# Deeper software pipeline for the attention output: two-bank divide, doubled even_out, reordered back-transposes, and the waits around them

A Trainium2 kernel in raw Bass, reviewed for correctness before it was run.

## The reference

~~~python
import numpy as np
import jax
import jax.numpy as jnp
def _softmax(x, axis=-1):
    return jax.nn.softmax(x, axis=axis)
def _gelu(x):
    return jax.nn.gelu(x, approximate=True)
def _silu(x):
    return jax.nn.silu(x)
def _sigmoid(x):
    return jax.nn.sigmoid(x)
def _layernorm(x, axis=-1, eps=1e-05):
    m = jnp.mean(x, axis=axis, keepdims=True)
    v = jnp.var(x, axis=axis, keepdims=True)
    return (x - m) / jnp.sqrt(v + eps)
def _scatter_add(tgt, idx, src, axis=0):
    return tgt.at[idx].add(src)
def _segment_sum(src, seg, n):
    return jax.ops.segment_sum(src, seg, n)
kernel_name = 'mk_conv_preact_d1_conv_nchw256_r2_e9e849'
def setup_inputs(seed: int=0):
    np.random.seed(seed)
    _w = jnp.asarray
    def _rec_inputs():
        import jax
        import jax.numpy as jnp
        _gk = jax.random.key(seed)
        x = -8.268e-05 + 0.9999 * jax.random.normal(jax.random.fold_in(_gk, 1), (4, 128, 112, 112), jnp.float32)
        return x
    x = _rec_inputs()
    def _L0_conv_setup():
        import jax, jax.numpy as jnp
        import numpy as np
        WS = 7
        HEADS = 8
        SHIFT = WS // 2
        key = jax.random.key(seed)
        k1, k2, k3 = jax.random.split(key, 3)
        B, C, H, W = (4, 128, 112, 112)
        x = jax.random.normal(k1, (B, C, H, W), dtype=jnp.float32)
        w_qkv = jax.random.normal(k2, (3 * C, C), dtype=jnp.float32) * (1.0 / np.sqrt(C))
        b_qkv = jax.random.normal(k3, (3 * C,), dtype=jnp.float32) * 0.02
        return {'x': x, 'w_qkv': w_qkv, 'b_qkv': b_qkv}
    _L0_conv_all = _L0_conv_setup()
    _L0_conv_in = {k: v for k, v in _L0_conv_all.items() if k in ('w_qkv', 'b_qkv')}
    del _L0_conv_all
    return {'x': x, 'L0_conv_w_qkv': _L0_conv_in['w_qkv'], 'L0_conv_b_qkv': _L0_conv_in['b_qkv']}
def reference(x, L0_conv_w_qkv, L0_conv_b_qkv):
    import jax
    import jax.numpy as jnp
    def _L0_conv_ref(x, w_qkv, b_qkv):
        import jax, jax.numpy as jnp
        import numpy as np
        WS = 7
        HEADS = 8
        SHIFT = WS // 2
        B, C, H, W = x.shape
        hd = C // HEADS
        Hn, Wn = (H // WS, W // WS)
        xs = jnp.roll(x, (-SHIFT, -SHIFT), axis=(-2, -1))
        qkv = jnp.einsum('bchw,oc->bohw', xs, w_qkv) + b_qkv[None, :, None, None]
        w = qkv.reshape(B, 3, HEADS, hd, Hn, WS, Wn, WS)
        w = jnp.transpose(w, (1, 0, 4, 6, 2, 5, 7, 3))
        w = w.reshape(3, B, Hn, Wn, HEADS, WS * WS, hd)
        q, k, v = (w[0], w[1], w[2])
        scale = 1.0 / np.sqrt(hd)
        scores = jnp.einsum('bxyhqd,bxyhkd->bxyhqk', q, k) * scale
        attn = jax.nn.softmax(scores, axis=-1)
        out = jnp.einsum('bxyhqk,bxyhkd->bxyhqd', attn, v)
        out = out.reshape(B, Hn, Wn, HEADS, WS, WS, hd)
        out = jnp.transpose(out, (0, 3, 6, 1, 4, 2, 5))
        out = out.reshape(B, C, H, W)
        out = jnp.roll(out, (SHIFT, SHIFT), axis=(-2, -1))
        return out
    def _gn(v, G=32, eps=1e-05):
        B_, C_, H_, W_ = v.shape
        g = v.reshape(B_, G, C_ // G, H_, W_)
        m = jnp.mean(g, axis=(2, 3, 4), keepdims=True)
        s = jnp.var(g, axis=(2, 3, 4), keepdims=True)
        return ((g - m) / jnp.sqrt(s + eps)).reshape(v.shape)
    def _ln_c(v, eps=1e-06):
        m = jnp.mean(v, axis=1, keepdims=True)
        s = jnp.var(v, axis=1, keepdims=True)
        return (v - m) / jnp.sqrt(s + eps)
    def _ln_t(v, eps=1e-05):
        m = jnp.mean(v, axis=-1, keepdims=True)
        s = jnp.var(v, axis=-1, keepdims=True)
        return (v - m) / jnp.sqrt(s + eps)
    def _to_tokens(v):
        B_, C_, H_, W_ = v.shape
        return v.reshape(B_, C_, H_ * W_).transpose(0, 2, 1)
    def _from_tokens(t, like):
        B_, C_, H_, W_ = like.shape
        return t.transpose(0, 2, 1).reshape(B_, C_, H_, W_)
    x = x + _L0_conv_ref(_gn(x), L0_conv_w_qkv, L0_conv_b_qkv)
    return x
_drawn_inputs = setup_inputs
def setup_inputs(seed=0):
    import zlib
    import numpy as np
    out = dict(_drawn_inputs(seed))
    spreads = {}
    factors = {}
    for name, (base, spread) in spreads.items():
        noise = np.random.default_rng([zlib.crc32(name.encode()), seed]).standard_normal(out[name].shape)
        drawn = base * np.exp(spread * noise) if base else spread * noise
        out[name] = jnp.asarray(drawn.astype(out[name].dtype))
    for name, factor in factors.items():
        out[name] = (out[name] * factor).astype(out[name].dtype)
    return out
~~~

## The kernel before

This version passed the check below.

~~~python
import numpy as np
import concourse.bass as bass
from concourse import mybir
from contextlib import ExitStack
B, C, H, W = 4, 128, 112, 112
WS, SHIFT, HEADS, GN_GROUPS = 7, 3, 8, 32
HD = C // HEADS
PER = C // GN_GROUPS
EPS = 1e-5
TOK = WS * WS
BANDS = H // WS
NW = W // WS
GW = NW // 2
GT = GW * TOK
PAIRS = GW // 2
HP = HEADS // 2
PC = 2 * HD
ROWS2 = 2 * TOK
PITCH = 64
KROWS = PITCH + TOK
BAND = WS * W
SLOTS = 2 * BANDS
GROUPS = B * BANDS * 2
STAT = 448
CHUNKS = H * W // STAT
Q_LEN = GW * ROWS2
Q_PAD = 128 - ROWS2
NEWTON = 4
AGG = 14 + 4 * NEWTON
X_SCALE, W_SCALE = 8.0, 256.0
QK_SCALE = 1.0 / 16
def window_attention(nc, x, w_qkv, b_qkv, out):
    f32, f16, i32 = mybir.dt.float32, mybir.dt.float16, mybir.dt.int32
    ALU, ACT, AX = mybir.AluOpType, mybir.ActivationFunctionType, mybir.AxisListType
    x_v = x.rearrange("b c h w -> b c (h w)")
    out_v = out.rearrange("b c h w -> b c (h w)")
    ctx = ExitStack()
    with ctx:
        def sb(name, shape, dt=f32):
            return ctx.enter_context(nc.sbuf_tensor(name, shape, dt))
        def sem(name):
            return ctx.enter_context(nc.semaphore(name))
        image = sb("image", [C, SLOTS * BAND])
        xn = sb("xn", [C, GW, TOK])
        xn_hi, xn_lo = sb("xn_hi", [C, 2, GW, PITCH], f16), sb("xn_lo", [C, 2, GW, PITCH], f16)
        k32 = sb("k32", [C, GT])
        q32 = sb("q32", [C, GW, 2, TOK])
        k_hi, k_lo = sb("k_hi", [C, 2, GT], f16), sb("k_lo", [C, 2, GT], f16)
        q_hi, q_lo = sb("q_hi", [C, 2, Q_LEN + Q_PAD], f16), sb("q_lo", [C, 2, Q_LEN + Q_PAD], f16)
        row_max = sb("row_max", [ROWS2, 2, 2, GW])
        shifted = sb("shifted", [ROWS2, 2, 2, GW, TOK])
        probs = sb("probs", [ROWS2, 2, HP, GW, PITCH])
        probs_t = sb("probs_t", [KROWS, 2, HP, ROWS2])
        v_rows = sb("v_rows", [KROWS, 2, PAIRS, HP, 2, PC + 1])
        inv_sum = sb("inv_sum", [ROWS2, 2, HP * 2])
        mixed = sb("mixed", [ROWS2, PAIRS, 2, HP, PC])
        even_out = sb("even_out", [C, GW // 2, TOK])
        both_out = sb("both_out", [C, 2, GW, TOK])
        stage = sb("stage", [C, 2 * BAND])
        w_nat = sb("w_nat", [C, 3, C])
        w_t = sb("w_t", [C, 3, C])
        w_hi, w_lo = sb("w_hi", [C, 3, C], f16), sb("w_lo", [C, 3, C], f16)
        bias = sb("bias", [C, 3])
        ident = sb("ident", [C, C])
        head_of = sb("head_of", [C, HEADS])
        even_odd = sb("even_odd", [C, 2])
        size = sb("size", [C, 3])
        size_b = sb("size_b", [C, 3])
        size_all = sb("size_all", [C, 3])
        fit = sb("fit", [C, 3])
        qk_fit = sb("qk_fit", [C, 2])
        q_scale, q_bias = sb("q_scale", [C, 2]), sb("q_bias", [C, 2])
        v_scale = sb("v_scale", [C, 2])
        k_bias = sb("k_bias", [C, 1])
        exp_scale = sb("exp_scale", [C, 1])
        stats = sb("stats", [C, CHUNKS, 6])
        mean_blk, var_blk = sb("mean_blk", [C, 32]), sb("var_blk", [C, 32])
        mean_row, var_row = sb("mean_row", [C, 32]), sb("var_row", [C, 32])
        work_a, work_b = sb("work_a", [C, 32]), sb("work_b", [C, 32])
        g_mean, g_var, rs, rs_t = (sb(n, [C, 8]) for n in ("g_mean", "g_var", "rs", "rs_t"))
        half_bits = sb("half_bits", [C, 8], i32)
        agg = sb("agg", [C, 2])
        mean_c, rstd_c = sb("mean_c", [C, 32]), sb("rstd_c", [C, 32])
        psum = ctx.enter_context(nc.psum_tensor("psum", [128, 8, 512], f32))
        S_BANKS, T_BANKS, PV_BANKS = slice(0, 2), (3, 2), (4, 5)
        K_BANK, Q_BANK, V_BANK, BACK_BANKS = 2, 6, 7, (6, 7)
        loaded0 = [sem(f"loaded_first_{n}") for n in range(4)]
        loaded = [None] + [sem(f"loaded_image_{b}") for b in range(1, B)]
        w_loaded, stored = sem("w_loaded"), sem("stored")
        consts, sized, w_transposed, ready = (sem(n) for n in ("consts", "sized", "w_transposed", "ready"))
        pool_chain, dve_chain, agg_chain = sem("pool_chain"), sem("dve_chain"), sem("agg_chain")
        stats_done, waited, waited_sp = sem("stats_done"), sem("waited"), sem("waited_sp")
        x_high, x_split = sem("x_high"), sem("x_split")
        xn_ready, q_mm, k_mm, v_mm = sem("xn_ready"), sem("q_mm"), sem("k_mm"), sem("v_mm")
        q_evac, k_evac, v_evac = sem("q_evac"), sem("k_evac"), sem("v_evac")
        k_high, q_high, k_split, q_split = sem("k_high"), sem("q_high"), sem("k_split"), sem("q_split")
        s_mm = [sem("s_mm_0"), sem("s_mm_1")]
        max_done = [sem("max_done_0"), sem("max_done_1")]
        sub_done = [sem("sub_done_0"), sem("sub_done_1")]
        exp_done = [sem("exp_done_0"), sem("exp_done_1")]
        pt_mm, pt_evac, pv_mm = sem("pt_mm"), sem("pt_evac"), sem("pv_mm")
        inv_done, norm_done = sem("inv_done"), sem("norm_done")
        back_mm, even_done, both_done, add_done = sem("back_mm"), sem("even_done"), sem("both_done"), sem("add_done")
        def wait(engine, semaphore, count):
            if not isinstance(count, int) or count > 0:
                engine.wait_ge(semaphore, count)
        def in_windows(flat, first, n):
            rows = flat.rearrange("p (r c) -> p r c", c=W)[:, :, first:first + n * WS]
            return rows.rearrange("p r (w c) -> p w r c", c=WS)
        def pieces(half):
            if half == 0:
                return [(0, GW, 0, WS, SHIFT)]
            first = SHIFT + GW * WS
            return [(0, GW - 1, 0, WS, first), (GW - 1, 1, 0, WS - SHIFT, W - (WS - SHIFT)), (GW - 1, 1, WS - SHIFT, SHIFT, 0)]
        def token_view(tokens, piece):
            w0, n, c0, nc_, _ = piece
            return tokens[:, w0:w0 + n, :].rearrange("p w (r c) -> p w r c", c=WS)[:, :, :, c0:c0 + nc_]
        def pixel_view(flat, piece):
            w0, n, c0, nc_, first = piece
            if n > 1:
                return in_windows(flat, first, n)
            rows = flat.rearrange("p (r c) -> p r c", c=W)[:, :, first:first + nc_]
            return rows.rearrange("p r (w c) -> p w r c", c=nc_)
        block = ctx.enter_context(nc.Block())
        @block.sync
        def _(sp):
            sp.dma_start(w_nat[:, :, :], w_qkv.rearrange("(j o) c -> o j c", j=3)).then_inc(w_loaded, 16)
            sp.dma_start(bias[:, :], b_qkv.rearrange("(j o) -> o j", j=3), allow_slow_non_contiguous=True).then_inc(w_loaded, 16)
            def load_rows(b, row, n, semaphore, slot_row):
                sp.dma_start(image[:, slot_row * W:(slot_row + n) * W],
                             x_v[b, :, row * W:(row + n) * W]).then_inc(semaphore, 16)
            quarter = H // 4
            for n in range(3):
                load_rows(0, n * quarter + SHIFT, quarter, loaded0[n], n * quarter)
            load_rows(0, 3 * quarter + SHIFT, quarter - SHIFT, loaded0[3], 3 * quarter)
            load_rows(0, 0, SHIFT, loaded0[3], H - SHIFT)
            load_rows(1, SHIFT, H - SHIFT, loaded[1], H)
            load_rows(1, 0, SHIFT, loaded[1], 2 * H - SHIFT)
            def store_band(b, y):
                t = b * BANDS + y
                sp.wait_ge(add_done, 2 * t + 2)
                sp.sem_inc(waited_sp, 1)
                at = (y & 1) * BAND
                top = (WS - SHIFT) * W
                src = stage[:, bass.ds(at, BAND)]
                sp.dma_start(out_v[bass.ds(b, 1), :, bass.ds((y * WS + SHIFT) * W, top)].rearrange("b c n -> c (b n)"),
                             src[:, 0:top]).then_inc(stored, 16)
                sp.dma_start(out_v[bass.ds(b, 1), :, bass.ds(((y + 1) & (BANDS - 1)) * BAND, BAND - top)]
                             .rearrange("b c n -> c (b n)"), src[:, top:BAND]).then_inc(stored, 16)
            def load_band(b_static, y):
                at = (b_static % 2) * BANDS * BAND + y * BAND
                top = (WS - SHIFT) * W
                slot = image[:, bass.ds(at, BAND)]
                sp.dma_start(slot[:, 0:top], x_v[b_static, :, bass.ds((y * WS + SHIFT) * W, top)]).then_inc(loaded[b_static], 16)
                sp.dma_start(slot[:, top:BAND], x_v[b_static, :, bass.ds(((y + 1) & (BANDS - 1)) * BAND, BAND - top)]
                             ).then_inc(loaded[b_static], 16)
            def wait_stored(b, y):
                sp.wait_ge(stored, 32 * (b * BANDS + y) + 32)
                sp.sem_inc(waited_sp, 1)
            for b in range(2):
                with sp.Fori(0, BANDS) as y:
                    store_band(b, y)
                    load_band(b + 2, y)
                    sp.wait_ge(loaded[b + 2], 32 * y + 32)
                    wait_stored(b, y)
            with sp.Fori(2, B) as b:
                with sp.Fori(0, BANDS) as y:
                    store_band(b, y)
                    wait_stored(b, y)
        @block.gpsimd
        def _(pool):
            nc.gpsimd.memset(ident[:, :], 0.0).then_inc(pool_chain, 1)
            nc.gpsimd.memset(head_of[:, :], 1.0).then_inc(pool_chain, 1)
            pool.wait_ge(pool_chain, 2)
            nc.gpsimd.affine_select(out=ident[:, :], in_=ident[:, :], compare_op=ALU.not_equal, fill=1.0, base=0,
                                    pattern=[[-1, C]], channel_multiplier=1).then_inc(consts, 1)
            nc.gpsimd.affine_select(out=head_of[:, :], in_=head_of[:, :], compare_op=ALU.is_ge, fill=0.0, base=0,
                                    pattern=[[-HD, HEADS]], channel_multiplier=1).then_inc(pool_chain, 1)
            pool.wait_ge(pool_chain, 3)
            nc.gpsimd.affine_select(out=head_of[:, :], in_=head_of[:, :], compare_op=ALU.is_ge, fill=0.0, base=HD - 1,
                                    pattern=[[HD, HEADS]], channel_multiplier=-1).then_inc(consts, 1)
            nc.gpsimd.memset(probs[:, :, :, :, TOK:PITCH], 0.0).then_inc(consts, 1)
            nc.gpsimd.memset(q_hi[:, :, Q_LEN:], 0.0).then_inc(consts, 1)
            nc.gpsimd.memset(q_lo[:, :, Q_LEN:], 0.0).then_inc(consts, 1)
            nc.gpsimd.memset(v_rows[:, :, :, :, :, :], 0.0).then_inc(pool_chain, 1)
            pool.wait_ge(pool_chain, 4)
            nc.gpsimd.memset(v_rows[0:TOK, :, :, :, 0, PC:PC + 1], 1.0).then_inc(consts, 1)
            nc.gpsimd.memset(v_rows[PITCH:KROWS, :, :, :, 1, PC:PC + 1], 1.0).then_inc(consts, 1)
            pool.wait_ge(sized, 1)
            pool.wait_ge(consts, 7)
            nc.gpsimd.partition_all_reduce(size_all[:, :], size[:, :], C, bass.bass_isa.ReduceOp.max).then_inc(consts, 1)
            def split_x(g, par):
                wait(pool, v_mm, g - 1)
                pool.wait_ge(xn_ready, g + 1)
                pool.sem_inc(waited, 1)
                nc.gpsimd.tensor_scalar(xn_hi[:, par, :, 0:TOK], xn[:, :, :], 1.0, 0.0, ALU.mult, ALU.add).then_inc(x_high, 1)
                pool.wait_ge(x_high, g + 1)
                nc.gpsimd.tensor_tensor(xn_lo[:, par, :, 0:TOK], xn[:, :, :], xn_hi[:, par, :, 0:TOK],
                                        ALU.subtract).then_inc(x_split, 1)
            def split(g, par):
                pool.wait_ge(k_evac, g + 1)
                wait(pool, s_mm[1], g - 1)
                pool.sem_inc(waited, 1)
                nc.gpsimd.tensor_scalar(k_hi[:, par, :], k32[:, :], 1.0, 0.0, ALU.mult, ALU.add).then_inc(k_high, 1)
                pool.wait_ge(k_high, g + 1)
                nc.gpsimd.tensor_tensor(k_lo[:, par, :], k32[:, :], k_hi[:, par, :], ALU.subtract).then_inc(k_split, 1)
                pool.wait_ge(q_evac, g + 1)
                q_flat = q32[:, :, :, :].rearrange("p w e q -> p (w e q)")
                pool.sem_inc(waited, 1)
                nc.gpsimd.tensor_scalar(q_hi[:, par, 0:Q_LEN], q_flat, 1.0, 0.0, ALU.mult, ALU.add).then_inc(q_high, 1)
                pool.wait_ge(q_high, g + 1)
                nc.gpsimd.tensor_tensor(q_lo[:, par, 0:Q_LEN], q_flat, q_hi[:, par, 0:Q_LEN], ALU.subtract).then_inc(q_split, 1)
            def add_image(g, t, half):
                pool.wait_ge(both_done, 2 * g + 2)
                if half == 0:
                    wait(pool, stored, 32 * (t - 1))
                at, st = (t & (SLOTS - 1)) * BAND, (t & 1) * BAND
                for piece in pieces(half):
                    last = nc.gpsimd.tensor_tensor(pixel_view(stage[:, bass.ds(st, BAND)], piece), token_view(both_out[:, half], piece),
                                                   pixel_view(image[:, bass.ds(at, BAND)], piece), ALU.add)
                last.then_inc(add_done, 1)
            split_x(0, 0)
            split_x(1, 1)
            split(0, 0)
            split(1, 1)
            split_x(2, 0)
            split(2, 0)
            split_x(3, 1)
            def two_steps(i):
                split(2 * i + 3, 1)
                split_x(2 * i + 4, 0)
                add_image(2 * i, i, 0)
                split(2 * i + 4, 0)
                split_x(2 * i + 5, 1)
                add_image(2 * i + 1, i, 1)
            two_steps(0)
            two_steps(1)
            with pool.Fori(2, GROUPS // 2 - 2) as i:
                two_steps(i)
            split(GROUPS - 1, 1)
            for g in range(GROUPS - 4, GROUPS):
                add_image(g, g // 2, g % 2)
        @block.scalar
        def _(act):
            act.wait_ge(ready, 1)
            def evac_qk(g):
                act.wait_ge(k_mm, g + 1)
                wait(act, k_split, g)
                nc.scalar.activation(k32[:, :], psum[:, K_BANK, 0:GT], ACT.Identity, bias=k_bias[:, 0:1],
                                     scale=QK_SCALE).then_inc(k_evac, 1)
                act.wait_ge(q_mm, g + 1)
                wait(act, q_split, g)
                q = psum[:, Q_BANK, 0:GT].rearrange("p (w q) -> p w q", q=TOK)
                for e in range(2):
                    last = nc.scalar.activation(q32[:, :, e, :], q, ACT.Identity, bias=q_bias[:, e:e + 1],
                                                scale=q_scale[:, e:e + 1])
                last.then_inc(q_evac, 1)
            def evac_probs_t(c, p):
                act.wait_ge(pt_mm, 4 * c + p + 1)
                wait(act, pv_mm, 4 * c + p - 1)
                nc.scalar.copy(probs_t[:, p % 2, :, :], psum[0:KROWS, T_BANKS[p % 2], 0:HP * ROWS2]
                               .rearrange("p (h q) -> p h q", h=HP)).then_inc(pt_evac, 1)
            def evac_v(g, par):
                act.wait_ge(v_mm, g + 1)
                wait(act, pv_mm, 4 * (g - 1))
                v = psum[:, V_BANK, :].rearrange("p (a h d) -> p a h d", a=PAIRS, h=HP)
                nc.scalar.copy(v_rows[0:TOK, par, :, :, 0, 0:PC], v[0:TOK])
                nc.scalar.copy(v_rows[PITCH:KROWS, par, :, :, 1, 0:PC], v[PITCH:KROWS]).then_inc(v_evac, 1)
            def exp(g, par, j):
                act.wait_ge(sub_done[j], g + 1)
                wait(act, pt_mm, 4 * (g - 1))
                nc.scalar.activation(probs[:, par, 2 * j:2 * j + 2, :, 0:TOK], shifted[:, j, :, :, :], ACT.Exp,
                                     scale=exp_scale[0:ROWS2, 0:1]).then_inc(exp_done[j], 1)
            def evac_back(c, n):
                act.wait_ge(back_mm, 2 * c + n + 1)
                wait(act, both_done, 2 * c + n)
                back = psum[:, BACK_BANKS[n], 0:GW // 2 * ROWS2].rearrange("p (w e q) -> p w e q", e=2, q=TOK)
                nc.scalar.activation(even_out[:, :, :], back[:, :, 0, :], ACT.Identity, bias=bias[:, 2:3],
                                     scale=v_scale[:, 0:1]).then_inc(even_done, 1)
            def step(g, par, ahead=True, behind=2):
                if behind >= 2:
                    evac_back(g - 2, 1)
                if ahead:
                    evac_qk(g + 1)
                if behind:
                    evac_probs_t(g - 1, 0)
                    evac_probs_t(g - 1, 1)
                evac_v(g, par)
                exp(g, par, 0)
                if behind:
                    evac_probs_t(g - 1, 2)
                    evac_probs_t(g - 1, 3)
                exp(g, par, 1)
                if behind:
                    evac_back(g - 1, 0)
            evac_qk(0)
            step(0, 0, behind=0)
            step(1, 1, behind=1)
            step(2, 0)
            with act.Fori(1, GROUPS // 2 - 1) as i:
                step(2 * i + 1, 1)
                step(2 * i + 2, 0)
            step(GROUPS - 1, 1, ahead=False)
            evac_back(GROUPS - 2, 1)
            for p in range(PAIRS):
                evac_probs_t(GROUPS - 1, p)
            evac_back(GROUPS - 1, 0)
            evac_back(GROUPS - 1, 1)
        @block.vector
        def _(dve):
            chained = [0]
            def chain(instruction):
                chained[0] += 1
                instruction.then_inc(dve_chain, 1)
                dve.wait_ge(dve_chain, chained[0])
            chain(nc.vector.memset(mean_blk[:, :], 0.0))
            chain(nc.vector.memset(var_blk[:, :], 0.0))
            chain(nc.vector.memset(xn_hi[:, :, :, TOK:PITCH], 0.0))
            chain(nc.vector.memset(xn_lo[:, :, :, TOK:PITCH], 0.0))
            dve.wait_ge(w_loaded, 32)
            chain(nc.vector.tensor_reduce(size[:, :], w_nat[:, :, :], AX.X, ALU.add, apply_absolute_value=True))
            chain(nc.vector.tensor_reduce(size_b[:, :], bias[:, :].rearrange("p (j o) -> p j o", o=1), AX.X, ALU.add,
                                          apply_absolute_value=True))
            nc.vector.tensor_tensor(size[:, :], size[:, :], size_b[:, :], ALU.add).then_inc(sized, 1)
            dve.wait_ge(consts, 8)
            chain(nc.vector.tensor_reduce(even_odd[:, :], head_of[:, :].rearrange("p (h e) -> p e h", e=2), AX.X, ALU.add))
            chain(nc.vector.tensor_scalar(size_all[:, :], size_all[:, :], 1e-12, 1.0 / W_SCALE, ALU.max, ALU.mult))
            chain(nc.vector.reciprocal(fit[:, :], size_all[:, :]))
            chain(nc.vector.tensor_scalar(qk_fit[:, :], fit[:, 0:2], X_SCALE * QK_SCALE, None, ALU.mult))
            chain(nc.vector.tensor_scalar(q_scale[:, :], even_odd[:, :], QK_SCALE, None, ALU.mult))
            chain(nc.vector.tensor_scalar(q_bias[:, :], even_odd[:, :], bias[:, 0:1], qk_fit[:, 0:1], ALU.mult, ALU.mult))
            chain(nc.vector.tensor_scalar(k_bias[:, :], qk_fit[:, 1:2], bias[:, 1:2], None, ALU.mult))
            chain(nc.vector.tensor_scalar(v_scale[:, :], even_odd[:, :], size_all[:, 2:3], 1.0 / X_SCALE, ALU.mult, ALU.mult))
            chain(nc.vector.tensor_scalar(exp_scale[:, :], size_all[:, 0:1], size_all[:, 1:2], None, ALU.mult))
            chain(nc.vector.tensor_scalar(exp_scale[:, :], exp_scale[:, :], float(HD) ** -0.5 / (X_SCALE * QK_SCALE) ** 2, None,
                                          ALU.mult))
            dve.wait_ge(w_transposed, 1)
            for n in range(3):
                chain(nc.vector.tensor_scalar(w_t[:, n, :], psum[:, Q_BANK, n * C:(n + 1) * C], fit[:, n:n + 1], None, ALU.mult))
            chain(nc.vector.tensor_copy(w_hi[:, :, :], w_t[:, :, :]))
            nc.vector.tensor_tensor(w_lo[:, :, :], w_t[:, :, :], w_hi[:, :, :], ALU.subtract).then_inc(ready, 1)
            def take_stats(at, chunk):
                nc.vector.bn_stats(stats[:, bass.ds(chunk, 1), :].rearrange("p o s -> p (o s)"),
                                   image[:, bass.ds(at, STAT)]).then_inc(stats_done, 1)
            def aggregate(b):
                links = [0]
                def link(instruction):
                    links[0] += 1
                    instruction.then_inc(agg_chain, 1)
                    dve.wait_ge(agg_chain, b * AGG + links[0])
                def grouped(rows):
                    return rows[:, :].rearrange("p (g c) -> p g c", c=PER)
                dve.wait_ge(stats_done, CHUNKS * (b + 1))
                link(nc.vector.bn_aggr(agg[:, :], stats[:, :, :].rearrange("p n s -> p (n s)")))
                nc.vector.tensor_copy(mean_blk[:, 0:1], agg[:, 0:1])
                link(nc.vector.tensor_copy(var_blk[:, 0:1], agg[:, 1:2]))
                nc.vector.transpose(mean_row[:, :], mean_blk[:, :])
                link(nc.vector.transpose(var_row[:, :], var_blk[:, :]))
                link(nc.vector.tensor_reduce(g_mean[:, :], grouped(mean_row), AX.X, ALU.add))
                link(nc.vector.tensor_scalar(g_mean[:, :], g_mean[:, :], 1.0 / PER, None, ALU.mult))
                link(nc.vector.tensor_tensor(grouped(work_a), grouped(mean_row),
                                             g_mean[:, :, None].broadcast_to([C, 8, PER]), ALU.subtract))
                link(nc.vector.tensor_tensor(work_b[:, :], work_a[:, :], work_a[:, :], ALU.mult))
                link(nc.vector.tensor_tensor(work_a[:, :], work_b[:, :], var_row[:, :], ALU.add))
                link(nc.vector.tensor_reduce(g_var[:, :], grouped(work_a), AX.X, ALU.add))
                link(nc.vector.tensor_scalar(g_var[:, :], g_var[:, :], 1.0 / PER, EPS, ALU.mult, ALU.add))
                link(nc.vector.tensor_scalar(half_bits[:, :], g_var[:, :].bitcast(i32), 1, None, ALU.logical_shift_right))
                link(nc.vector.tensor_scalar(rs[:, :].bitcast(i32), half_bits[:, :], -1.0, float(0x5F3759DF), ALU.mult, ALU.add))
                for _ in range(NEWTON):
                    link(nc.vector.tensor_tensor(rs_t[:, :], rs[:, :], rs[:, :], ALU.mult))
                    link(nc.vector.tensor_tensor(rs_t[:, :], rs_t[:, :], g_var[:, :], ALU.mult))
                    link(nc.vector.tensor_scalar(rs_t[:, :], rs_t[:, :], -0.5, 1.5, ALU.mult, ALU.add))
                    link(nc.vector.tensor_tensor(rs[:, :], rs[:, :], rs_t[:, :], ALU.mult))
                nc.vector.tensor_copy(grouped(mean_row), g_mean[:, :, None].broadcast_to([C, 8, PER]))
                link(nc.vector.tensor_scalar(grouped(var_row), rs[:, :, None].broadcast_to([C, 8, PER]), X_SCALE, None, ALU.mult))
                nc.vector.transpose(mean_c[:, :], mean_row[:, :])
                link(nc.vector.transpose(rstd_c[:, :], var_row[:, :]))
                assert links[0] == AGG
            def normalise(g, t, half):
                wait(dve, x_split, g)
                at = (t & (SLOTS - 1)) * BAND
                for piece in pieces(half):
                    last = nc.vector.tensor_scalar(token_view(xn, piece),
                                                   pixel_view(image[:, bass.ds(at, BAND)], piece),
                                                   mean_c[:, 0:1], rstd_c[:, 0:1], ALU.subtract, ALU.mult)
                last.then_inc(xn_ready, 1)
            def maximum(g, j):
                dve.wait_ge(s_mm[j], g + 1)
                nc.vector.tensor_reduce(row_max[:, j, :, :], psum[0:ROWS2, S_BANKS, 0:GT]
                                        .rearrange("p h (w k) -> p h w k", k=TOK), AX.X, ALU.max).then_inc(max_done[j], 1)
            def subtract(g, j):
                dve.wait_ge(max_done[j], g + 1)
                wait(dve, exp_done[j], g)
                nc.vector.tensor_tensor(shifted[:, j, :, :, :], psum[0:ROWS2, S_BANKS, 0:GT]
                                        .rearrange("p h (w k) -> p h w k", k=TOK),
                                        row_max[:, j, :, :, None].broadcast_to([ROWS2, 2, GW, TOK]),
                                        ALU.subtract).then_inc(sub_done[j], 1)
            def divide(c, p):
                rows = psum[0:ROWS2, PV_BANKS[p % 2], 0:HP * 2 * (PC + 1)].rearrange("p (n d) -> p n d", d=PC + 1)
                dve.wait_ge(pv_mm, 4 * c + p + 1)
                nc.vector.reciprocal(inv_sum[:, p % 2, :], rows[:, :, PC]).then_inc(inv_done, 1)
                dve.wait_ge(inv_done, 4 * c + p + 1)
                wait(dve, back_mm, 2 * (c - 1) + p // 2 + 1)
                nc.vector.tensor_tensor(mixed[:, p, :, :, :].rearrange("p w h d -> p (w h) d"), rows[:, :, 0:PC],
                                        inv_sum[:, p % 2, :, None].broadcast_to([ROWS2, HP * 2, PC]), ALU.mult).then_inc(norm_done, 1)
            def join(c, par, n):
                dve.wait_ge(even_done, 2 * c + n + 1)
                wait(dve, add_done, c - 1)
                back = psum[:, BACK_BANKS[n], 0:GW // 2 * ROWS2].rearrange("p (w e q) -> p w e q", e=2, q=TOK)
                nc.vector.scalar_tensor_tensor(both_out[:, par, GW // 2 * n:GW // 2 * (n + 1), :], back[:, :, 1, :],
                                               v_scale[:, 1:2], even_out[:, :, :], ALU.mult, ALU.add).then_inc(both_done, 1)
            def step(g, t2, par, chunk=None, image_at=None, ahead=True, behind=2):
                maximum(g, 0)
                if behind >= 2:
                    join(g - 2, par, 1)
                subtract(g, 0)
                if chunk is not None:
                    take_stats(image_at + chunk * STAT, chunk)
                if ahead:
                    normalise(g + 2, t2, par)
                maximum(g, 1)
                if behind:
                    divide(g - 1, 0)
                subtract(g, 1)
                if behind:
                    for p in range(1, PAIRS):
                        divide(g - 1, p)
                    join(g - 1, 1 - par, 0)
            def two_steps(i, chunk=None, image_at=None, new_image=None):
                step(2 * i + 1, i + 1, 1, chunk, image_at)
                if new_image is not None:
                    aggregate(new_image)
                step(2 * i + 2, i + 2, 0, None if chunk is None else chunk + 1, image_at)
            for n in range(4):
                dve.wait_ge(loaded0[n], 16 if n < 3 else 32)
                with dve.Fori(n * CHUNKS // 4, (n + 1) * CHUNKS // 4) as chunk:
                    take_stats(chunk * STAT, chunk)
            aggregate(0)
            normalise(0, 0, 0)
            normalise(1, 0, 1)
            step(0, 1, 0, behind=0)
            dve.wait_ge(loaded[1], 32)
            step(1, 1, 1, 0, BANDS * BAND, behind=1)
            step(2, 2, 0, 1, BANDS * BAND)
            two_steps(1, 2, BANDS * BAND)
            with dve.Fori(2, CHUNKS // 2) as i:
                two_steps(i, 2 * i, BANDS * BAND)
            for b in (1, 2):
                first = b * BANDS - 2
                two_steps(first, new_image=b)
                two_steps(first + 1)
                at = ((b + 1) % 2) * BANDS * BAND
                dve.wait_ge(loaded[b + 1], 32 * -(-2 * STAT // BAND))
                two_steps(first + 2, 0, at)
                dve.wait_ge(loaded[b + 1], 32 * BANDS)
                with dve.Fori(1, CHUNKS // 2) as n:
                    two_steps(n + (first + 2), 2 * n, at)
            two_steps((B - 1) * BANDS - 2, new_image=B - 1)
            with dve.Fori((B - 1) * BANDS - 1, GROUPS // 2 - 2) as i:
                two_steps(i)
            step(GROUPS - 3, B * BANDS - 1, 1)
            step(GROUPS - 2, None, 0, ahead=False)
            step(GROUPS - 1, None, 1, ahead=False)
            join(GROUPS - 2, 0, 1)
            for p in range(PAIRS):
                divide(GROUPS - 1, p)
            join(GROUPS - 1, 1, 0)
            join(GROUPS - 1, 1, 1)
        @block.tensor
        def _(pe):
            pe.wait_ge(w_loaded, 32)
            pe.wait_ge(consts, 8)
            for j in range(3):
                last = nc.tensor.transpose(psum[:, Q_BANK, j * C:(j + 1) * C], w_nat[:, j, :], ident[:, :])
            last.then_inc(w_transposed, 1)
            pe.wait_ge(ready, 1)
            products = ((w_hi, xn_hi), (w_hi, xn_lo), (w_lo, xn_hi))
            def project_qk(g, par):
                pe.wait_ge(x_split, g + 1)
                wait(pe, pt_evac, 4 * (g - 2))
                for n, (w, xs) in enumerate(products):
                    last = nc.tensor.matmul(psum[:, K_BANK, 0:GT], w[:, 1, :], xs[:, par, :, 0:TOK], start=n == 0, stop=n == 2)
                last.then_inc(k_mm, 1)
                if isinstance(g, int):
                    wait(pe, q_evac, g)
                wait(pe, both_done, 2 * g - 5)
                for n, (w, xs) in enumerate(products):
                    last = nc.tensor.matmul(psum[:, Q_BANK, 0:GT], w[:, 0, :], xs[:, par, :, 0:TOK], start=n == 0, stop=n == 2)
                last.then_inc(q_mm, 1)
            def project_v(g, par):
                if isinstance(g, int):
                    wait(pe, v_evac, g)
                wait(pe, both_done, 2 * (g - 1))
                for p in range(PAIRS):
                    for n, (w, xs) in enumerate(products):
                        last = nc.tensor.matmul(psum[:, V_BANK, p * C:(p + 1) * C],
                                                xs[:, par, 2 * p:2 * p + 2, :].rearrange("p w k -> p (w k)"),
                                                w[:, 2, :], start=n == 0, stop=n == 2, skip_group_check=True)
                last.then_inc(v_mm, 1)
            def scores(g, par, j):
                if j == 0:
                    pe.wait_ge(k_split, g + 1)
                    pe.wait_ge(q_split, g + 1)
                wait(pe, sub_done[1 - j], g + j)
                for w in range(GW):
                    for n, (q, k) in enumerate(((q_hi, k_hi), (q_hi, k_lo), (q_lo, k_hi))):
                        for h in (2 * j, 2 * j + 1):
                            rows = slice(h * PC, (h + 1) * PC)
                            last = nc.tensor.matmul(psum[:, h - 2 * j, w * TOK:(w + 1) * TOK], q[rows, par, w * ROWS2:w * ROWS2 + 128],
                                                    k[rows, par, w * TOK:(w + 1) * TOK], start=n == 0,
                                                    stop=n == 2, skip_group_check=True)
                last.then_inc(s_mm[j], 1)
            def transpose_probs(c, par, p, ahead=True):
                if p == 0:
                    pe.wait_ge(exp_done[0], c + 1)
                    pe.wait_ge(exp_done[1], c + 1)
                    wait(pe, pt_evac, 4 * c - 1)
                elif p == 1:
                    if ahead:
                        pe.wait_ge(k_evac, c + 3)
                    else:
                        pe.wait_ge(pt_evac, 4 * c)
                else:
                    pe.wait_ge(pt_evac, 4 * c + p - 1)
                for h in range(HP):
                    last = nc.tensor.transpose(psum[0:KROWS, T_BANKS[p % 2], h * ROWS2:(h + 1) * ROWS2],
                                               probs[:, par, h, 2 * p:2 * p + 2, :].rearrange("p w k -> p (w k)")[:, 0:KROWS],
                                               ident[0:ROWS2, 0:ROWS2])
                last.then_inc(pt_mm, 1)
            def weighted_sum(c, par, p):
                pe.wait_ge(pt_evac, 4 * c + p + 1)
                pe.wait_ge(v_evac, c + 1)
                wait(pe, norm_done, 4 * c + p - 1)
                sums = psum[0:ROWS2, PV_BANKS[p % 2], 0:2 * HP * (PC + 1)].rearrange("p (w h d) -> p w h d", w=2, h=HP)
                for h in range(HP):
                    last = nc.tensor.matmul(sums[:, :, h, :], probs_t[:, p % 2, h, :], v_rows[:, par, p, h, :, :],
                                            start=True, stop=True, skip_group_check=True)
                last.then_inc(pv_mm, 1)
            def transpose_back(c, n, ahead=True):
                if n == 1:
                    wait(pe, v_evac, c + 2 if ahead else GROUPS)
                elif ahead:
                    pe.wait_ge(q_evac, c + 3)
                else:
                    pe.wait_ge(both_done, 2 * c - 1)
                pe.wait_ge(norm_done, 4 * c + 2 * (n + 1))
                for w in range(GW // 2):
                    last = nc.tensor.transpose(psum[:, BACK_BANKS[n], w * ROWS2:(w + 1) * ROWS2],
                                               mixed[:, 2 * n + w // 2, w % 2, :, :].rearrange("p h d -> p (h d)"),
                                               ident[0:ROWS2, 0:ROWS2])
                last.then_inc(back_mm, 1)
            def step(g, par, ahead=True, behind=2):
                scores(g, par, 0)
                if behind >= 2:
                    transpose_back(g - 2, 1)
                if ahead:
                    project_qk(g + 1, 1 - par)
                if behind:
                    transpose_probs(g - 1, 1 - par, 0)
                    transpose_probs(g - 1, 1 - par, 1, ahead)
                project_v(g, par)
                scores(g, par, 1)
                if behind:
                    weighted_sum(g - 1, 1 - par, 0)
                    transpose_probs(g - 1, 1 - par, 2)
                    weighted_sum(g - 1, 1 - par, 1)
                    transpose_probs(g - 1, 1 - par, 3)
                    weighted_sum(g - 1, 1 - par, 2)
                    weighted_sum(g - 1, 1 - par, 3)
                    transpose_back(g - 1, 0, ahead)
            project_qk(0, 0)
            step(0, 0, behind=0)
            step(1, 1, behind=1)
            step(2, 0)
            with pe.Fori(1, GROUPS // 2 - 1) as i:
                step(2 * i + 1, 1)
                step(2 * i + 2, 0)
            step(GROUPS - 1, 1, ahead=False)
            transpose_back(GROUPS - 2, 1)
            for p in range(PAIRS):
                transpose_probs(GROUPS - 1, 1, p, ahead=False)
                weighted_sum(GROUPS - 1, 1, p)
            transpose_back(GROUPS - 1, 0, ahead=False)
            transpose_back(GROUPS - 1, 1, ahead=False)
_INS = ["x", "L0_conv_w_qkv", "L0_conv_b_qkv"]
_OUT = (B, C, H, W)
def kernel(**inputs):
    import numpy as _np
    import concourse.bacc as _bacc
    from concourse.bass_utils import run_bass_kernel_spmd as _run
    nc = _bacc.Bacc("TRN2", target_bir_lowering=False, num_devices=1)
    arrays, args = {}, []
    for name in _INS:
        a = _np.ascontiguousarray(inputs[name])
        arrays[f"in_{name}_dram"] = a
        args.append(nc.dram_tensor(f"in_{name}_dram", a.shape, mybir.dt.from_np(a.dtype), kind="ExternalInput").ap())
    args.append(nc.dram_tensor("out_dram", _OUT, mybir.dt.float32, kind="ExternalOutput").ap())
    window_attention(nc, *args)
    r = _run(nc, [arrays], core_ids=[0])
    return r.results[0]["out_dram"]
~~~

## The change

The change moves the second half of the weighted sum and the first back-transpose of a window group one step later, and the second back-transpose later within its step, so that TensorE always has independent work while VectorE and ScalarE finish the softmax. It normalises two pairs of windows with one `reciprocal` and one `tensor_tensor` across PSUM banks 4 and 5, which halves the number of VectorE divide instructions. `even_out` gets one slot per half, so `evac_back` for one half no longer waits for the `join` of the other. The semaphore counts on `norm_done`, `inv_done`, `both_done`, `q_evac` and `v_evac` are restated for the new order.

~~~diff
--- before.py
+++ after.py
@@ -51,11 +51,11 @@
         shifted = sb("shifted", [ROWS2, 2, 2, GW, TOK])
         probs = sb("probs", [ROWS2, 2, HP, GW, PITCH])
         probs_t = sb("probs_t", [KROWS, 2, HP, ROWS2])
         v_rows = sb("v_rows", [KROWS, 2, PAIRS, HP, 2, PC + 1])
-        inv_sum = sb("inv_sum", [ROWS2, 2, HP * 2])
+        inv_sum = sb("inv_sum", [ROWS2, 2, 2, HP * 2])
         mixed = sb("mixed", [ROWS2, PAIRS, 2, HP, PC])
-        even_out = sb("even_out", [C, GW // 2, TOK])
+        even_out = sb("even_out", [C, 2, GW // 2, TOK])
         both_out = sb("both_out", [C, 2, GW, TOK])
         stage = sb("stage", [C, 2 * BAND])
         w_nat = sb("w_nat", [C, 3, C])
         w_t = sb("w_t", [C, 3, C])
@@ -81,9 +81,9 @@
         half_bits = sb("half_bits", [C, 8], i32)
         agg = sb("agg", [C, 2])
         mean_c, rstd_c = sb("mean_c", [C, 32]), sb("rstd_c", [C, 32])
         psum = ctx.enter_context(nc.psum_tensor("psum", [128, 8, 512], f32))
-        S_BANKS, T_BANKS, PV_BANKS = slice(0, 2), (3, 2), (4, 5)
+        S_BANKS, T_BANKS, PV_BANKS = slice(0, 2), (3, 2), slice(4, 6)
         K_BANK, Q_BANK, V_BANK, BACK_BANKS = 2, 6, 7, (6, 7)
         loaded0 = [sem(f"loaded_first_{n}") for n in range(4)]
         loaded = [None] + [sem(f"loaded_image_{b}") for b in range(1, B)]
         w_loaded, stored = sem("w_loaded"), sem("stored")
@@ -272,39 +272,41 @@
                 nc.scalar.activation(probs[:, par, 2 * j:2 * j + 2, :, 0:TOK], shifted[:, j, :, :, :], ACT.Exp,
                                      scale=exp_scale[0:ROWS2, 0:1]).then_inc(exp_done[j], 1)
             def evac_back(c, n):
                 act.wait_ge(back_mm, 2 * c + n + 1)
-                wait(act, both_done, 2 * c + n)
+                wait(act, both_done, 2 * c + n - 1)
                 back = psum[:, BACK_BANKS[n], 0:GW // 2 * ROWS2].rearrange("p (w e q) -> p w e q", e=2, q=TOK)
-                nc.scalar.activation(even_out[:, :, :], back[:, :, 0, :], ACT.Identity, bias=bias[:, 2:3],
+                nc.scalar.activation(even_out[:, n, :, :], back[:, :, 0, :], ACT.Identity, bias=bias[:, 2:3],
                                      scale=v_scale[:, 0:1]).then_inc(even_done, 1)
             def step(g, par, ahead=True, behind=2):
-                if behind >= 2:
-                    evac_back(g - 2, 1)
                 if ahead:
                     evac_qk(g + 1)
+                evac_v(g, par)
                 if behind:
                     evac_probs_t(g - 1, 0)
                     evac_probs_t(g - 1, 1)
-                evac_v(g, par)
+                if behind >= 2:
+                    evac_back(g - 2, 0)
+                    evac_back(g - 2, 1)
                 exp(g, par, 0)
                 if behind:
                     evac_probs_t(g - 1, 2)
                     evac_probs_t(g - 1, 3)
                 exp(g, par, 1)
-                if behind:
-                    evac_back(g - 1, 0)
             evac_qk(0)
             step(0, 0, behind=0)
             step(1, 1, behind=1)
             step(2, 0)
             with act.Fori(1, GROUPS // 2 - 1) as i:
                 step(2 * i + 1, 1)
                 step(2 * i + 2, 0)
             step(GROUPS - 1, 1, ahead=False)
+            evac_probs_t(GROUPS - 1, 0)
+            evac_probs_t(GROUPS - 1, 1)
+            evac_back(GROUPS - 2, 0)
             evac_back(GROUPS - 2, 1)
-            for p in range(PAIRS):
-                evac_probs_t(GROUPS - 1, p)
+            evac_probs_t(GROUPS - 1, 2)
+            evac_probs_t(GROUPS - 1, 3)
             evac_back(GROUPS - 1, 0)
             evac_back(GROUPS - 1, 1)
         @block.vector
         def _(dve):
@@ -394,39 +396,38 @@
                 nc.vector.tensor_tensor(shifted[:, j, :, :, :], psum[0:ROWS2, S_BANKS, 0:GT]
                                         .rearrange("p h (w k) -> p h w k", k=TOK),
                                         row_max[:, j, :, :, None].broadcast_to([ROWS2, 2, GW, TOK]),
                                         ALU.subtract).then_inc(sub_done[j], 1)
-            def divide(c, p):
-                rows = psum[0:ROWS2, PV_BANKS[p % 2], 0:HP * 2 * (PC + 1)].rearrange("p (n d) -> p n d", d=PC + 1)
-                dve.wait_ge(pv_mm, 4 * c + p + 1)
-                nc.vector.reciprocal(inv_sum[:, p % 2, :], rows[:, :, PC]).then_inc(inv_done, 1)
-                dve.wait_ge(inv_done, 4 * c + p + 1)
-                wait(dve, back_mm, 2 * (c - 1) + p // 2 + 1)
-                nc.vector.tensor_tensor(mixed[:, p, :, :, :].rearrange("p w h d -> p (w h) d"), rows[:, :, 0:PC],
-                                        inv_sum[:, p % 2, :, None].broadcast_to([ROWS2, HP * 2, PC]), ALU.mult).then_inc(norm_done, 1)
+            def divide(c, n):
+                rows = psum[0:ROWS2, PV_BANKS, 0:HP * 2 * (PC + 1)].rearrange("p a (n d) -> p a n d", d=PC + 1)
+                dve.wait_ge(pv_mm, 4 * c + 2 * n + 2)
+                nc.vector.reciprocal(inv_sum[:, n, :, :], rows[:, :, :, PC]).then_inc(inv_done, 1)
+                dve.wait_ge(inv_done, 2 * c + n + 1)
+                wait(dve, back_mm, 2 * (c - 1) + n + 1)
+                nc.vector.tensor_tensor(mixed[:, 2 * n:2 * n + 2, :, :, :].rearrange("p a w h d -> p a (w h) d"), rows[:, :, :, 0:PC],
+                                        inv_sum[:, n, :, :, None].broadcast_to([ROWS2, 2, HP * 2, PC]), ALU.mult).then_inc(norm_done, 1)
             def join(c, par, n):
                 dve.wait_ge(even_done, 2 * c + n + 1)
                 wait(dve, add_done, c - 1)
                 back = psum[:, BACK_BANKS[n], 0:GW // 2 * ROWS2].rearrange("p (w e q) -> p w e q", e=2, q=TOK)
                 nc.vector.scalar_tensor_tensor(both_out[:, par, GW // 2 * n:GW // 2 * (n + 1), :], back[:, :, 1, :],
-                                               v_scale[:, 1:2], even_out[:, :, :], ALU.mult, ALU.add).then_inc(both_done, 1)
+                                               v_scale[:, 1:2], even_out[:, n, :, :], ALU.mult, ALU.add).then_inc(both_done, 1)
             def step(g, t2, par, chunk=None, image_at=None, ahead=True, behind=2):
                 maximum(g, 0)
+                subtract(g, 0)
                 if behind >= 2:
-                    join(g - 2, par, 1)
-                subtract(g, 0)
+                    divide(g - 2, 1)
                 if chunk is not None:
                     take_stats(image_at + chunk * STAT, chunk)
                 if ahead:
                     normalise(g + 2, t2, par)
                 maximum(g, 1)
+                subtract(g, 1)
+                if behind >= 2:
+                    join(g - 2, par, 0)
+                    join(g - 2, par, 1)
                 if behind:
                     divide(g - 1, 0)
-                subtract(g, 1)
-                if behind:
-                    for p in range(1, PAIRS):
-                        divide(g - 1, p)
-                    join(g - 1, 1 - par, 0)
             def two_steps(i, chunk=None, image_at=None, new_image=None):
                 step(2 * i + 1, i + 1, 1, chunk, image_at)
                 if new_image is not None:
                     aggregate(new_image)
@@ -460,11 +461,13 @@
                 two_steps(i)
             step(GROUPS - 3, B * BANDS - 1, 1)
             step(GROUPS - 2, None, 0, ahead=False)
             step(GROUPS - 1, None, 1, ahead=False)
+            divide(GROUPS - 2, 1)
+            join(GROUPS - 2, 0, 0)
             join(GROUPS - 2, 0, 1)
-            for p in range(PAIRS):
-                divide(GROUPS - 1, p)
+            divide(GROUPS - 1, 0)
+            divide(GROUPS - 1, 1)
             join(GROUPS - 1, 1, 0)
             join(GROUPS - 1, 1, 1)
         @block.tensor
         def _(pe):
@@ -482,16 +485,16 @@
                     last = nc.tensor.matmul(psum[:, K_BANK, 0:GT], w[:, 1, :], xs[:, par, :, 0:TOK], start=n == 0, stop=n == 2)
                 last.then_inc(k_mm, 1)
                 if isinstance(g, int):
                     wait(pe, q_evac, g)
-                wait(pe, both_done, 2 * g - 5)
+                wait(pe, both_done, 2 * (g - 4) + 1)
                 for n, (w, xs) in enumerate(products):
                     last = nc.tensor.matmul(psum[:, Q_BANK, 0:GT], w[:, 0, :], xs[:, par, :, 0:TOK], start=n == 0, stop=n == 2)
                 last.then_inc(q_mm, 1)
             def project_v(g, par):
                 if isinstance(g, int):
                     wait(pe, v_evac, g)
-                wait(pe, both_done, 2 * (g - 1))
+                wait(pe, both_done, 2 * (g - 3) + 2)
                 for p in range(PAIRS):
                     for n, (w, xs) in enumerate(products):
                         last = nc.tensor.matmul(psum[:, V_BANK, p * C:(p + 1) * C],
                                                 xs[:, par, 2 * p:2 * p + 2, :].rearrange("p w k -> p (w k)"),
@@ -529,60 +532,70 @@
                 last.then_inc(pt_mm, 1)
             def weighted_sum(c, par, p):
                 pe.wait_ge(pt_evac, 4 * c + p + 1)
                 pe.wait_ge(v_evac, c + 1)
-                wait(pe, norm_done, 4 * c + p - 1)
-                sums = psum[0:ROWS2, PV_BANKS[p % 2], 0:2 * HP * (PC + 1)].rearrange("p (w h d) -> p w h d", w=2, h=HP)
+                wait(pe, norm_done, 2 * c + p // 2)
+                sums = psum[0:ROWS2, PV_BANKS.start + p % 2, 0:2 * HP * (PC + 1)].rearrange("p (w h d) -> p w h d", w=2, h=HP)
                 for h in range(HP):
                     last = nc.tensor.matmul(sums[:, :, h, :], probs_t[:, p % 2, h, :], v_rows[:, par, p, h, :, :],
                                             start=True, stop=True, skip_group_check=True)
                 last.then_inc(pv_mm, 1)
-            def transpose_back(c, n, ahead=True):
-                if n == 1:
-                    wait(pe, v_evac, c + 2 if ahead else GROUPS)
-                elif ahead:
-                    pe.wait_ge(q_evac, c + 3)
+            def transpose_back(c, n, projected=True):
+                if not projected:
+                    pe.wait_ge(both_done, 2 * c + n - 1)
+                elif n == 0:
+                    pe.wait_ge(q_evac, c + 4)
                 else:
-                    pe.wait_ge(both_done, 2 * c - 1)
-                pe.wait_ge(norm_done, 4 * c + 2 * (n + 1))
+                    pe.wait_ge(v_evac, c + 3)
+                pe.wait_ge(norm_done, 2 * c + n + 1)
                 for w in range(GW // 2):
                     last = nc.tensor.transpose(psum[:, BACK_BANKS[n], w * ROWS2:(w + 1) * ROWS2],
                                                mixed[:, 2 * n + w // 2, w % 2, :, :].rearrange("p h d -> p (h d)"),
                                                ident[0:ROWS2, 0:ROWS2])
                 last.then_inc(back_mm, 1)
             def step(g, par, ahead=True, behind=2):
                 scores(g, par, 0)
                 if behind >= 2:
-                    transpose_back(g - 2, 1)
+                    weighted_sum(g - 2, par, 2)
+                    weighted_sum(g - 2, par, 3)
                 if ahead:
                     project_qk(g + 1, 1 - par)
+                project_v(g, par)
                 if behind:
                     transpose_probs(g - 1, 1 - par, 0)
                     transpose_probs(g - 1, 1 - par, 1, ahead)
-                project_v(g, par)
                 scores(g, par, 1)
+                if behind >= 2:
+                    transpose_back(g - 2, 0, ahead)
+                    transpose_back(g - 2, 1)
                 if behind:
                     weighted_sum(g - 1, 1 - par, 0)
+                    weighted_sum(g - 1, 1 - par, 1)
                     transpose_probs(g - 1, 1 - par, 2)
-                    weighted_sum(g - 1, 1 - par, 1)
                     transpose_probs(g - 1, 1 - par, 3)
-                    weighted_sum(g - 1, 1 - par, 2)
-                    weighted_sum(g - 1, 1 - par, 3)
-                    transpose_back(g - 1, 0, ahead)
             project_qk(0, 0)
             step(0, 0, behind=0)
             step(1, 1, behind=1)
             step(2, 0)
             with pe.Fori(1, GROUPS // 2 - 1) as i:
                 step(2 * i + 1, 1)
                 step(2 * i + 2, 0)
             step(GROUPS - 1, 1, ahead=False)
-            transpose_back(GROUPS - 2, 1)
-            for p in range(PAIRS):
-                transpose_probs(GROUPS - 1, 1, p, ahead=False)
-                weighted_sum(GROUPS - 1, 1, p)
-            transpose_back(GROUPS - 1, 0, ahead=False)
-            transpose_back(GROUPS - 1, 1, ahead=False)
+            last = GROUPS - 1
+            weighted_sum(last - 1, 0, 2)
+            weighted_sum(last - 1, 0, 3)
+            transpose_probs(last, 1, 0, ahead=False)
+            transpose_probs(last, 1, 1, ahead=False)
+            transpose_back(last - 1, 0, projected=False)
+            transpose_back(last - 1, 1, projected=False)
+            weighted_sum(last, 1, 0)
+            weighted_sum(last, 1, 1)
+            transpose_probs(last, 1, 2, ahead=False)
+            transpose_probs(last, 1, 3, ahead=False)
+            weighted_sum(last, 1, 2)
+            weighted_sum(last, 1, 3)
+            transpose_back(last, 0, projected=False)
+            transpose_back(last, 1, projected=False)
 _INS = ["x", "L0_conv_w_qkv", "L0_conv_b_qkv"]
 _OUT = (B, C, H, W)
 def kernel(**inputs):
     import numpy as _np
~~~

## The check

The check is the build for the chip, then a run in the instruction-level simulator with its race detector on. The run must end, and the outputs must be finite and agree with the reference within bounds. The ways it can end:

A. it passes
B. a data race: two accesses to the same memory (SBUF, PSUM or DRAM) that nothing orders, a PSUM bank conflict among them
C. a semaphore race: a wait that different increments can meet, or an increment or clear that is not ordered with a wait and can change what the wait sees
D. deadlock or hang: instructions wait on each other for ever, whether the build finds the cycle, the simulator stops, or the run times out
E. NaN or inf turns up in an output or on the way
F. wrong values: finite, but they differ from the reference by more than the check allows
G. a read of memory that was never written or still holds another tile's data, or an access out of bounds
H. the build refuses the kernel: no space, an operand or instruction that the hardware rules do not allow, or a check of the builder such as low-precision accumulation
I. the chip stops the program with an error

## The review, before the run

The steady state was traced for step g. TensorE runs scores(g,0), ws(g-2,2..3), qk(g+1), v(g), tp(g-1,0..1), scores(g,1), tb(g-2,0..1), ws(g-1,0..1), tp(g-1,2..3). Here ws, tp and tb stand for `weighted_sum`, `transpose_probs` and `transpose_back`.

**Banks 6 and 7 (Q/V against back) carry the highest risk.**
- tb(g-2,0) waits `q_evac, c + 4` = g+2, so the Q result of group g+1 has left bank 6.
- The next writer is qk(g+2). It waits `both_done, 2 * (g - 4) + 1`, which is 2(g-2)+1, exactly join(g-2,0). That join waited on `even_done`, so ScalarE's read is covered too.
- Inside the loop qk has no `q_evac` wait, but the preceding tb already made TensorE wait for it. Groups 1 to 3 are ints and wait directly.
- tb(g-2,1) waits `v_evac, c + 3` = g+1. v(g+1) waits `both_done` 2(g-2)+2, which is join(g-2,1).
- First loop trip (g=3): qk(4) waits for 1 and v(3) waits for 2. Neither is negative.

**Banks 4 and 5.** `divide(c, n)` waits `pv_mm, 4 * c + 2 * n + 2`, so both banks are complete. ws(c,p) waits `norm_done, 2 * c + p // 2`. For p=0,1 this is divide(c-1,1), and for p=2,3 it is divide(c,0). No bank is rewritten under the reader.

**Banks 2 and 3.** tp(c,1) waits `k_evac` c+3. qk(g+1) waits `pt_evac` 4(g-1), the last probability evacuation of g-2. Bank 3 waits `4 * c - 1` and `4 * c + 1`. These remain correct after the reorder.

**SBUF reuse.**
- `mixed[:, 2n:2n+2]` is rewritten after `back_mm` 2(c-1)+n+1, which is tb(c-1,n).
- `even_out[:, n]` is rewritten after `both_done` 2c+n-1, which is join(c-1,n).
- `inv_sum[:, n]` is ordered through `pv_mm`, because its ws already waited for the previous divides.
- `v_rows[par]` is rewritten after `pv_mm` 4(g-1), which is ws(g-2,3) and is now issued at the start of step g.
- `probs_t` still waits for the ws two places back.
- `both_out[par]` waits `add_done` c-1, which is add_image(c-2).

**Increment order.** `pv_mm` advances c:0,1 in step c+1 and c:2,3 in step c+2. `norm_done` advances divide(g-2,1), then divide(g-1,0). `back_mm`, `even_done` and `both_done` advance by half within a group. Each has one producing engine and is monotone.

**Deadlock.** Every wait in step g is met by step g-1 or by earlier work in step g.
- divide(g-2,1) needs ws(g-2,3), which precedes tb(g-2,1).
- evac_back(g-2,·) needs the joins of g-3, from VectorE step g-1.
- divide(g-1,0) needs ws(g-1,1) and tb(g-2,0), both available before it.
- GpSimd's split(g) sits behind add_image(g-4), which needs join(g-4,1) from VectorE step g-2.
- The image wait before step 32b+3 needs `add_done` 32b, hence join(32b-1,1), done in step 32b+1.

**Epilogue, the place that deserves the least trust.**
- In step 127 the call `transpose_back(g - 2, 0, ahead)` takes the not-projected path and waits `both_done` 249, join(124,0). The Q result of 127 had already left bank 6, because tb(124,0) waited for `q_evac` 128.
- tb(125,1) waits `v_evac` 128.
- tb(126,0/1) waits 251/252, and tb(127,0/1) waits 253/254. The joins supply these in order.
- ws(127,0) needs `norm_done` 254, given by VectorE's trailing divide(126,1).
- ws(127,2) needs 255, given by divide(127,0), which needs `pv_mm` 510 and `back_mm` 253. There is no cycle.
- Rebinding `last` to an int is harmless, because the helpers bind their own `last`.

**Shapes and space.**
- `rows` is [98,2,8,33]. `mixed` and the broadcast `inv_sum` are [98,2,8,32] with three free dimensions, the same rank as `subtract`, which already spans two banks.
- Only one PSUM input is used, in line with the Trainium skill's PSUM page.
- The growth is 848 bytes per partition, for roughly 178 KB in all.

**Numerics and uninitialised reads.** The arithmetic is the same, and ws fills all 264 columns that are read.

Chances: A 92%, B 3%, C 0.5%, D 2%, E 0.3%, F 1%, G 0.4%, H 0.6%, I 0.2%.

Forecast: A

## The result

The version passed the check.

## Which parts matter

Each of these was run through the same check:

- the change without its part at lines 276 to 295 (from `wait(act, both_done, 2 * c + n)`) of the kernel before: was refused by the build ("AssertionError: activation free size mismatch: AP[0] has 392 elements per partition, AP[1] has 196 elements per partition /   line 243, in window_attention: @block.scalar /   line 298, in _: step(1, 1, behind=1)")

## Why

The pass rests on banks and buffers that change hands one step later than before, with the semaphore counts that guard them restated to match. Write tb for `transpose_back`, ws for `weighted_sum`, qk and v for the two projections. In step g TensorE issues ws(g-2,2..3), qk(g+1), v(g), the first `transpose_probs`, `scores(g, par, 1)`, tb(g-2,0..1), then ws(g-1,0..1).

**Banks 6 and 7.**
- Before tb(g-2,0) writes bank 6, `pe.wait_ge(q_evac, c + 4)` demands g+2, so the Q result of group g+1 has been evacuated. The old `c + 3` would be met by group g's evacuation, and the transpose could overwrite Q still being read (not run).
- tb(g-2,1) uses `pe.wait_ge(v_evac, c + 3)`, which is g+1, so v(g) is out of bank 7.
- The next writers are held by `wait(pe, both_done, 2 * (g - 4) + 1)` and `wait(pe, both_done, 2 * (g - 3) + 2)`. With each function's own g, these are join(g-4,0) and join(g-3,1), the last readers of those banks.
- Keeping the old qk count `2 * g - 5` would ask qk(g+1) for join(g-2,0). On TensorE qk(g+1) stands before tb(g-2,0) in the same step. The join needs `even_done`, which needs `back_mm` from that later tb, so the engines would wait for ever (not run).

**Banks 4 and 5.**
- One `divide` now reads both banks, and `dve.wait_ge(pv_mm, 4 * c + 2 * n + 2)` waits for both writers.
- `wait(pe, norm_done, 2 * c + p // 2)` keeps the next pair out until that divide ends.
- `norm_done` now rises twice per group instead of four times. With the old `4 * c + p - 1`, ws(0,3) would wait for 2, given by divide(0,1). That divide waits for `pv_mm` 4, which ws(0,3) itself supplies (not run).

**`even_out`.**
- Slot n is rewritten after `both_done` reaches `2 * c + n - 1`, which is join(c-1,n), its last reader.
- ScalarE now issues both `evac_back` calls for g-2 back to back, and a slot per half lets the second go ahead without waiting for the first join. With one slot and the old count, evac_back(g-2,1) would wait for join(g-2,0), which is ordered but adds a wait (not run). One slot with the new count would race (not run).
- The run without ScalarE's part was refused: "AP[0] has 392 elements per partition, AP[1] has 196 elements per partition". 392 is 2·4·49, the whole doubled buffer; 196 is one half. The `n` index is therefore required by shape.

**ScalarE queue order.** evac_back(g-2,0) stands before exp(g,0) and waits for tb(g-2,0), which TensorE issues after scores(g,1). That makes no cycle: scores(g,1) waits for `sub_done[0]` and not for `exp_done`, and the `q_evac`, `v_evac` and `norm_done` counts that the two tb wait for come from work that does not need exp(g,0).

**`mixed` and `inv_sum`.**
- `wait(dve, back_mm, 2 * (c - 1) + n + 1)` is tb(c-1,n), the last reader of that half of `mixed`.
- `inv_sum` has a slot per half. Before its rewrite, `pv_mm` already implies the earlier divide, because ws waited on `norm_done`.

**Drain.** ws(127,0) waits for 254, from divide(126,1). ws(127,2) waits for 255, from divide(127,0), which needs `pv_mm` 510 and `back_mm` 253. Both are issued earlier on TensorE.

The evidence does not settle which restated counts are individually necessary. The only left-out run stopped at the build, so it tests a shape and no ordering. No timing is shown, so any gain in speed is open.

## On a chip

The simulator pass does not show the accuracy of `ACT.Exp` on silicon, where the Trainium skill's page "ScalarE: Activation LUTs" reports a measured error of up to 165 ULP for exp on inputs in [1,2), nor whether the new order is faster. The first point rests on that page; for the second nothing is shown.

## The review in hindsight

The forecast was right. The deciding step was the trace of banks 6 and 7, which gave each wait its exact increment: "It waits `both_done, 2 * (g - 4) + 1`, which is 2(g-2)+1, exactly join(g-2,0)." The epilogue counts 249 to 255 were also worked out, and they hold.

One gap is real, though the run met no deadlock. "Every wait in step g is met by step g-1 or by earlier work in step g" is broader than the cases listed under it. The list omits ScalarE's new queue order, where evac_back(g-2,0) and evac_back(g-2,1) stand before exp(g,0) and wait on transposes that TensorE issues after scores(g,1). That order makes no cycle because `scores` waits on `sub_done[1 - j]` and not on `exp_done`, and nothing else those transposes wait for needs exp(g,0). The review also did not test the old counts against the new order, which would have shown why several of them had to change.

## What to carry to other kernels

When a pipeline stage moves one step later, recompute every wait on its semaphores as a named event (which group, which half). Check both directions: a count too small can let a bank be overwritten, and a count too large can ask for work that stands later on the same engine. When one instruction replaces two, work out every count on the semaphore it increments again from the new number of increments, drain included; plain halving does not give it, as `4 * c + p - 1` became `2 * c + p // 2` here. When a buffer gains a slot dimension, check its index at every reader and writer; here the build caught the missing index as a size mismatch.
